# A change to a kernel

A Trainium2 kernel in raw Bass. Each change is traced through the code before it is run; then its result is given, and at the end why.

## The inputs

The reference program's inputs, by name, type and shape:

~~~text
L0_attn_x: float32 [32, 256, 128]
L0_attn_Wkqv: float32 [16, 128, 264]
L0_attn_bkqv: float32 [16, 264]
L0_attn_Wp: float32 [128, 128]
L0_attn_bp: float32 [128]
L0_ffn_gate_w: float32 [16, 128]
L0_ffn_e_bias: float32 [16]
L0_ffn_gate_proj: float32 [16, 64, 128]
L0_ffn_up_proj: float32 [16, 64, 128]
L0_ffn_down_proj: float32 [16, 128, 64]
L0_ffn_shared_gate_w: float32 [64, 128]
L0_ffn_shared_up_w: float32 [64, 128]
L0_ffn_shared_down_w: float32 [128, 64]
L1_attn_wq: float32 [128, 128]
L1_attn_wk: float32 [128, 128]
L1_attn_wv: float32 [128, 128]
L1_attn_wo: float32 [128, 128]
L1_ffn_w1: float32 [128, 512]
L1_ffn_b1: float32 [512]
L1_ffn_w2: float32 [512, 128]
L1_ffn_b2: float32 [128]
~~~

## The kernel

This version passes the check below. Parts that the changes do not touch are left out, as marked.

~~~python
from contextlib import ExitStack
import concourse.bass as bass
from concourse import mybir
ALU = mybir.AluOpType
ACT = mybir.ActivationFunctionType
F32 = mybir.dt.float32
BF16 = mybir.dt.bfloat16
F32R = mybir.dt.float32r
AX_X = mybir.AxisListType.X
P = 128
H = 16
DH = P // H
N = 256
TB = N // P
VW = DH + 1
LN_EPS = 1e-5
E = 16
# ... lines 18 to 25 left out
CHUNK = 512
TC = CHUNK // P
WIDTH = 512
WB = WIDTH // P
# ... lines 30 to 32 left out
C_IDENT, C_MASK, C_ZSUM, C_LAST, C_WIDTH = 0, P, 2 * P, 3 * P, 4 * P
R_BP, R_EB, R_B2, R_WIDTH = 0, P, P + E, 2 * P + E
ROWS = 32
def after(engine, semaphore, count):
    if isinstance(count, int) and count <= 0:
        return
    engine.wait_ge(semaphore, count)
# ... lines 40 to 43 left out
class Names:
    def __init__(self, nc, stack):
        self.nc, self.stack = nc, stack
    def sb(self, name, shape, dt=F32):
        return self.stack.enter_context(self.nc.sbuf_tensor(name, shape, dt))
    def ps(self, name, shape, dt=F32):
        return self.stack.enter_context(self.nc.psum_tensor(name, shape, dt))
    def sem(self, name):
        return self.stack.enter_context(self.nc.semaphore(name))
def load_and_fold(nc, io, keep, tiles):
    with ExitStack() as stack:
        m = Names(nc, stack)
# ... lines 56 to 62 stand in the diff
        gate_rows = m.sb("gate_rows", [P, PAIRS, P])
# ... lines 64 to 72 left out
        eps = m.sb("eps_attn", [P, 1])
        bank = [m.ps(f"prep{i}", [P, 512]) for i in range(8)]
        ident_in, consts_in = m.sem("ident_in"), m.sem("consts_in")
        small_in, late_in = m.sem("small_in"), m.sem("late_in")
# ... lines 77 to 82 left out
        stats_done, var_done, std_done, inverted = m.sem("stats_done0"), m.sem("var_done0"), m.sem("std_done0"), m.sem("inverted0")
        bank_full, read_by_dve, read_by_act = m.sem("bank_full"), m.sem("read_by_dve"), m.sem("read_by_act")
        jobs = []
        DVE_COPY, ACT_COPY, ROUND, FOLD = range(4)
        def job(kind, parts, cols, items, dst):
            jobs.append((kind, parts, cols, items, dst))
        def transposes(kind, sources, dst, parts=P):
            items = [(slice(P * i, P * i + s.shape[0]), s, None) for i, s in enumerate(sources)]
            cols = P * len(sources) if sources[0].shape[0] == P else sources[0].shape[0]
            job(kind, parts, cols, items, dst)
        zsum = consts[:, C_ZSUM:C_ZSUM + P]
# ... lines 94 to 101 left out
        turned = len(jobs)
# ... lines 103 to 105 left out
                (keep.fold_hi[:, 4 * g:4 * g + 4, :], keep.fold_lo[:, 4 * g:4 * g + 4, :]))
# ... lines 107 to 113 stand in the diff
                transposes(ROUND, [rows[:, j, :] for j in range(j0, j0 + 4)], tuple(t[:, j0:j0 + 4, :] for t in pair))
# ... lines 115 to 117 left out
        down = down_cols[:, 0:E, :].rearrange("p (j e) i -> p j (e i)", e=2)
# ... lines 119 to 126 left out
        with nc.Block() as block:
            @block.sync
            def _(sp):
# ... lines 130 to 132 left out
                sp.dma_start(wkqv[:, 0:4, :], w[:, 0:4, :]).then_inc(wkqv_in[0], 16)
                row = lambda name: io[name].rearrange("(a n) -> a n", a=1)
                for dst, src in (
                    (bq_rows[:, :], io["L0_attn_bkqv"][:, P:2 * P]),
                    (bv_row[:, :].rearrange("a (h e) -> a h e", h=H),
                     io["L0_attn_bkqv"][:, 2 * P:2 * P + DH].rearrange("(a h) e -> a h e", a=1)),
# ... lines 139 to 145 stand in the diff
                    sp.dma_start(wkqv[:, 4 * g:4 * g + 4, :], w[:, 4 * g:4 * g + 4, :]).then_inc(wkqv_in[g], 16)
# ... lines 147 to 149 left out
                sp.dma_start(shared_rows[0:INTER, :], io["L0_ffn_shared_gate_w"]).then_inc(gate_in, 16)
# ... lines 151 to 156 left out
                for dst, src in (
# ... lines 158 to 162 left out
                    (keep.wp[:, :], io["L0_attn_Wp"]),
# ... lines 164 to 170 stand in the diff
                nc.gpsimd.memset(ones_row[:, :], 1.0).then_inc(ones_set, 1)
                for g in range(H // 4):
                    flat = lambda part: part[:, 4 * g:4 * g + 4, :].rearrange("p a b -> p (a b)")
                    pool.wait_ge(read_by_act, by_act(turned + g))
# ... lines 175 to 180 left out
            def _(pe):
                pe.wait_ge(ident_in, 16)
                pe.wait_ge(consts_in, 16)
# ... lines 184 to 190 stand in the diff
                        pe.wait_ge(ones_set, 1)
# ... lines 192 to 244 left out
            def _(dve):
# ... lines 246 to 250 left out
                def aggregates(some):
                    dve.wait_ge(stats_done, some[-1] + 1)
                    for t in some:
                        v.bn_aggr(keep.mv[:, t, :], keep.stats[:, t, :]).then_inc(var_done, 1)
# ... lines 255 to 258 left out
                for n, (kind, parts, cols, items, dst) in enumerate(jobs):
# ... lines 260 to 266 stand in the diff
                    if kind in (ACT_COPY, FOLD):
# ... lines 268 to 290 left out
        std, eps = m.sb(f"std_{name}", [P, tiles]), m.sb(f"eps_{name}", [P, 1])
# ... lines 292 to 295 left out
            def _(act):
                act.wait_ge(eps_set, 1)
                nc.scalar.activation(std[:, :], keep.mv[:, :, 1], ACT.Sqrt, bias=eps[:, 0:1]).then_inc(std_done, 1)
            @block.vector
            def _(dve):
                nc.vector.memset(eps[:, :], LN_EPS).then_inc(eps_set, 1)
                dve.wait_ge(std_done, 1)
                nc.vector.reciprocal(keep.rstd[:, :], std[:, :]).then_inc(inverted, 1)
                dve.wait_ge(inverted, 1)
                nc.vector.scalar_tensor_tensor(out=keep.shift[:, :], in0=keep.mv[:, :, 0], scalar=-1.0,
                                               in1=keep.rstd[:, :], op0=ALU.mult, op1=ALU.mult)
def causal_attention(nc, keep, batches):
    pairs = batches // 2
    PT = 2 * TB
# ... lines 310 to 320 left out
        xh = m.sb("xh0", [P, PT, P])
        xTs = m.sb("xTs0", [P, W2])
# ... lines 323 to 336 left out
        part_stats = m.sb("part_stats0", [P, PT, 6])
        part_mv = m.sb("part_mv0", [P, PT, 2])
# ... lines 339 to 341 left out
        o_ps = m.ps("o_ps0", [P, 512])
        misc = m.ps("misc0", [P, 512])
        set_up, cleared, stats_done = m.sem("set_up"), m.sem("cleared"), m.sem("stats_done1")
        v_cleared, var_done, mv_kept = m.sem("v_cleared0"), m.sem("var_done1"), m.sem("mv_kept1")
        xh_done, xh_turned, xTs_done = m.sem("xh_done"), m.sem("xh_turned"), m.sem("xTs_done")
# ... lines 347 to 351 left out
        o_copied, o_turned, rec_done, attn_done = m.sem("o_copied"), m.sem("o_turned"), m.sem("rec_done"), m.sem("attn_done")
        attn_turned, attnT_done, proj_ready, res_done = m.sem("attn_turned"), m.sem("attnT_done"), m.sem("proj_ready"), m.sem("res_done")
# ... lines 354 to 435 left out
        def pe_turn_attn(pe, p):
            pe.wait_ge(attn_done, (p + 1) * PT)
            for t in range(PT):
                last = nc.tensor.transpose(misc[:, t * P:(t + 1) * P], attn[:, t, :], keep.ident)
            last.then_inc(attn_turned, 1)
        def pe_project(pe, p):
            pe.wait_ge(attnT_done, p + 1)
            for t in range(PT):
                last = nc.tensor.matmul(misc[:, t * P:(t + 1) * P], attnT[:, t * P:(t + 1) * P], keep.wp[:, :],
                                        start=True, stop=True)
            last.then_inc(proj_ready, 1)
# ... lines 447 to 470 left out
        def act_attnT(act, p):
            act.wait_ge(attn_turned, p + 1)
            after(act, proj_ready, p)
            nc.scalar.copy(attnT[:, :], misc[:, :]).then_inc(attnT_done, 1)
# ... lines 475 to 527 left out
        def dve_copy_o(dve, p, g):
            dve.wait_ge(pv_done, (p * GROUPS + g + 1) * 2)
            after(dve, o_turned, p * PT)
            nc.vector.tensor_copy(o[:, :, g, :], o_ps[:, :].rearrange("p (a n) -> p a n", a=2)).then_inc(o_copied, 1)
# ... lines 532 to 540 left out
        def dve_residual(dve, p):
            dve.wait_ge(proj_ready, p + 1)
            dve.wait_ge(bp_added, p + 1)
            xs = keep.x[:, bass.ds(p * PT, PT), :]
            nc.vector.tensor_tensor(xs, misc[:, :].rearrange("p (t d) -> p t d", t=PT), xs, ALU.add
                                    ).then_inc(res_done, 1)
        def dve_stats(p):
            for t in range(PT):
                nc.vector.bn_stats(part_stats[:, t, :], keep.x[:, p * PT + t, :]).then_inc(stats_done, 1)
        def dve_aggregate(p):
            for t in range(PT):
                nc.vector.bn_aggr(part_mv[:, t, :], part_stats[:, t, :]).then_inc(var_done, 1)
        def dve_keep_moments(p):
            nc.vector.tensor_copy(keep.mv[:, bass.ds(p * PT, PT), :], part_mv[:, :, :]).then_inc(mv_kept, 1)
        def over_turns(engine, body):
            turns = pairs // 2
            def turn(r, first, last):
                for i in range(2):
                    body(2 * r + i, i, first and i == 0, last and i == 1)
# ... lines 560 to 565 left out
        END = pairs - 1
# ... lines 567 to 699 left out
def over_pairs(engine, pairs, body):
    body(0, True)
    if pairs > 1:
        body(1, False)
    if pairs > 2:
        with engine.Fori(2, pairs) as p:
            body(p, False)
# ... lines 707 to 713 left out
def moe(nc, keep, tiles):
    chunks = tiles // TC
    pairs = chunks // 2
# ... lines 717 to 719 left out
    RING, LAG, PIECE, XRING = 3, 2, 2, 4
# ... lines 721 to 732 left out
    with ExitStack() as stack:
        m = Names(nc, stack)
        xh = m.sb("xh1", [P, 2, TC, P])
        xTs = m.sb("xTs1", [P, XRING, CHUNK])
# ... lines 737 to 762 left out
        part_stats = m.sb("part_stats1", [P, TC, 6])
        part_mv = m.sb("part_mv1", [P, TC, 2])
# ... lines 765 to 767 left out
        y_ps = m.ps("y_ps", [P, 512])
        xh_done, xh_turned, xTs_done = m.sem("xh_done1"), m.sem("xh_turned1"), m.sem("xTs_done1")
# ... lines 770 to 776 left out
        down_done, res_done, stats_done = m.sem("down_done"), m.sem("res_done2"), m.sem("stats_done2")
        var_done, ahead_done = m.sem("var_done2"), m.sem("ahead_done")
# ... lines 779 to 931 left out
        def dve_residual(dve, c):
            dve.wait_ge(down_done, (c + 1) * BLOCKS)
            xs = keep.x[:, c * TC:(c + 1) * TC, :]
            nc.vector.tensor_tensor(xs, y_ps[:, :].rearrange("p (t d) -> p t d", t=TC), xs, ALU.add).then_inc(res_done, 1)
        def dve_stats(dve, c):
            dve.wait_ge(res_done, c + 1)
            for t in range(TC):
                nc.vector.bn_stats(part_stats[:, t, :], keep.x[:, c * TC + t, :]).then_inc(stats_done, 1)
        def dve_aggregate(dve, c):
            dve.wait_ge(stats_done, (c + 1) * TC)
            for t in range(TC):
                nc.vector.bn_aggr(keep.mv[:, c * TC + t, :], part_stats[:, t, :]).then_inc(var_done, 1)
        with nc.Block() as block:
# ... lines 945 to 1043 left out
            def _(dve):
# ... lines 1045 to 1074 left out
                        dve_route(dve, of_pair, part)
# ... lines 1076 to 1082 stand in the diff
    PITCH = 64
# ... lines 1084 to 1089 left out
    TURN = 3
    PRODUCTS = (0, 1, 2, 3)
    ROWS_BY_SCALAR = (0, 3)
# ... lines 1093 to 1098 stand in the diff
        xTs = m.sb("xTs3", [P, N])
# ... lines 1100 to 1108 left out
        rec = m.sb("rec3", [P, TB, H])
# ... lines 1110 to 1117 stand in the diff
        r_ps = [m.ps(f"r_ps{n}", [P, 512]) for n in range(2)]
# ... lines 1119 to 1122 left out
        inverse = spread(256, 128, "p (a j s h) -> p a j s h", a=2, s=2, h=H)
# ... lines 1124 to 1130 stand in the diff
        sides_done, inverse_done, masked_done, far_done = S_("sides_done"), S_("inverse_done"), S_("masked_done"), S_("far_done")
        inv_hi_done, rows_done, rows_turned, rowsT_done = S_("inv_hi_done"), S_("rows_done"), S_("rows_turned"), [S_(f"rowsT_done{n}") for n in range(2)]
        pair_ready, dist_done, u_done = S_("pair_ready"), S_("dist_done"), S_("u_done")
        raised = S_("raised")
# ... lines 1135 to 1140 stand in the diff
            return (i * HP + p) % RING
# ... lines 1142 to 1145 left out
        def pe_turn_x(pe, b):
            pe.wait_ge(xh_done, (b + 1) * TB)
# ... lines 1148 to 1152 left out
            last.then_inc(xh_turned, 1)
        def pe_qkv(pe, b, j):
            pe.wait_ge(xT_done, b + 1)
# ... lines 1156 to 1158 left out
                             stop=True).then_inc(qkv_ready, 1)
# ... lines 1160 to 1165 stand in the diff
                    at = (side * TB + j) * P
# ... lines 1167 to 1169 left out
        def pe_pairs(pe, b, p, i):
            pe.wait_ge(rowsT_done[p % 2], b * (HP // 2) + p // 2 + 1)
# ... lines 1172 to 1182 left out
        def pe_values(pe, b, g, i):
            pe.wait_ge(w_done, b * HP + 2 * g + 2)
            if g == 0:
# ... lines 1186 to 1191 stand in the diff
                    at = q % 2 * W2 + j * N
# ... lines 1193 to 1196 left out
        def pe_turn_o(pe, b, j, i, users):
            pe.wait_ge(o_copied, (b + 1) * 2)
            pe.wait_ge(hi_done, users * TB)
            pe.wait_ge(qkv_taken, users * TB)
            after(pe, attn_done, b * TB + j)
            for g in range(GROUPS):
                last = nc.tensor.transpose(misc[:, g * P:(g + 1) * P], o[:, i, g, j * P:(j + 1) * P], keep.ident)
            last.then_inc(o_turned, 1)
        def pe_turn_attn(pe, b):
            pe.wait_ge(attn_done, (b + 1) * TB)
            for j in range(TB):
                last = nc.tensor.transpose(misc[:, j * P:(j + 1) * P], attn[:, j, :], keep.ident)
            last.then_inc(attn_turned, 1)
        def pe_project(pe, b):
            pe.wait_ge(attnT_done, b + 1)
            for j in range(TB):
# ... lines 1213 to 1218 stand in the diff
                t = b * TB + j
                nc.scalar.activation(xh[:, j, :], keep.x[:, t, :], ACT.Identity, bias=keep.shift_col(t),
                                     scale=keep.rstd_col(t)).then_inc(xh_done, 1)
        def act_xT(act, b):
            act.wait_ge(xh_turned, b + 1)
            after(act, qkv_ready, b * TB)
            nc.scalar.copy(xTs[:, :], misc[:, 0:N]).then_inc(xT_done, 1)
# ... lines 1226 to 1255 left out
        def act_weights(act, b, p, i, logarithm):
            pair = u[:, slot(i, p), :]
            whole = p in PRODUCTS
            if logarithm:
                act.wait_ge(sum_done, b * HP + p + 1)
                nc.scalar.activation(pair, pair, ACT.Ln, bias=1.0 if whole else 0.0).then_inc(ln_done, 1)
            else:
                act.wait_ge(ln_done, b * HP + p + 1)
                nc.scalar.activation(pair, pair, ACT.Exp, scale=-1.0 if whole else -2.0).then_inc(w_done, 1)
        def act_attnT(act, b):
# ... lines 1266 to 1271 stand in the diff
        def pool_product(pool, b, p, i):
            pool.wait_ge(u_done, b * HP + p + 1)
            before = spare_user(b, p)
# ... lines 1275 to 1338 left out
        def dve_copy_o(dve, b, n, i):
            dve.wait_ge(pv_done, b * GROUPS + 2 * n + 2)
            after(dve, o_turned, (b - TURN + 1) * TB)
            nc.vector.tensor_copy(o[:, i, 2 * n:2 * n + 2, :], o_ps[:, :].rearrange("p (g n) -> p g n", g=2)
                                  ).then_inc(o_copied, 1)
        def dve_normalise(dve, b, j):
# ... lines 1345 to 1352 left out
        def dve_residual(dve, b):
            dve.wait_ge(proj_ready, b + 1)
# ... lines 1355 to 1378 stand in the diff
        with nc.Block() as block:
            @block.tensor
            def _(pe):
# ... lines 1382 to 1384 left out
# ... lines 1385 to 1391 stand in the diff
                            pe_pairs(pe, *following, i if p + 1 < HP else (i + 1) % TURN)
# ... lines 1393 to 1405 left out
                        if two_before:
# ... lines 1407 to 1410 left out
                            if p == PROJECT_AT:
                                pe_project(pe, b - 2)
# ... lines 1413 to 1429 stand in the diff
# ... lines 1430 to 1432 left out
# ... lines 1433 to 1443 stand in the diff
                    if one_after:
                        act_xT(act, b + 1)
                    for p in range(0, HP, 2):
                        if one_before:
# ... lines 1448 to 1455 stand in the diff
                            act_attnT(act, b - 2)
                        if one_after and p == 4:
# ... lines 1458 to 1468 stand in the diff
# ... lines 1469 to 1471 left out
# ... lines 1472 to 1479 stand in the diff
                        pool_sum(pool, b, p, i)
                over_batches(pool, body)
            @block.vector
            def _(dve):
# ... lines 1484 to 1488 left out
# ... lines 1489 to 1519 stand in the diff
                            dve_normalise(dve, b - 2, p - BACK_AT - 1)
# ... lines 1521 to 1525 left out
                        following = next_pair(b, p, one_after)
# ... lines 1527 to 1662 stand in the diff
        self.mv = m.sb("mv", [P, tiles, 2])
# ... lines 1664 to 1666 left out
        self.ident_f = m.sb("ident", [P, P])
# ... lines 1668 to 1674 stand in the diff
# ... lines 1675 to 1683 left out
    def rstd_col(self, t):
        return self.rstd[:, bass.ds(t, 1)] if not isinstance(t, int) else self.rstd[:, t:t + 1]
def two_blocks(nc, io, out, batches, stop=9):
    tiles = batches * TB
    with ExitStack() as stack:
        keep = Kept(Names(nc, stack), tiles)
        with ExitStack() as first:
# ... lines 1691 to 1694 left out
            if stop >= 2:
                rstd_of_all(nc, keep, tiles, "moe")
# ... lines 1697 to 1706 stand in the diff
            @block.sync
            def _(sp):
                y = out.rearrange("b (j p) d -> p (b j) d", p=P)
                sp.dma_start(y, keep.x[:, :, :]).then_inc(stored, 16)
                sp.wait_ge(stored, 16)
# ... lines 1712 to 1734 left out
    io = {name: nc.dram_tensor(name, a.shape, mybir.dt.from_np(a.dtype), kind="ExternalInput").ap()
          for name, a in arrays.items()}
# ... lines 1737 to 1741 left out
~~~

## The check

Each version is built for the chip and then run in the instruction-level simulator with its race detector on. The run must end, and the outputs must be finite and agree with the reference within bounds. A version can fail by a data race, a semaphore race, a deadlock, NaN or inf, wrong values, a read of memory that it has not written, or a refusal by the build. The simulator fills memory that was never written with NaN and refuses most reads of bytes that still belong to an earlier tile.

## Change 1, to the kernel above

~~~diff
--- before.py
+++ after.py
@@ -56,7 +56,6 @@
         consts = m.sb("consts_sb", [P, C_WIDTH])
         wkqv = m.sb("wkqv", [P, H, 2 * P + DH])
         bq_rows = m.sb("bq_rows", [H, P])
-        b1_rows = m.sb("b1_rows", [WB, P])
         bias_row = m.sb("bias_row", [1, R_WIDTH])
         bv_row = m.sb("bv_row", [1, P])
         ones_row = m.sb("ones_row", [1, P])
@@ -107,7 +106,6 @@
         job(DVE_COPY, P, P, [(slice(0, P), zsum, wkqv[:, :, 2 * P:2 * P + DH]),
                              (slice(0, P), consts[0:1, C_LAST:C_LAST + P], bv_row[:, :])], keep.wv0[:, :])
         job(DVE_COPY, P, R_WIDTH, [(slice(0, R_WIDTH), ones_row[:, :], bias_row[:, :])], keep.biases[:, :])
-        transposes(DVE_COPY, [b1_rows[:, :]], keep.b1T[:, :])
         gates = len(jobs)
         for rows, pair in ((gate_rows, keep.gateT), (up_rows, keep.upT)):
             for j0 in (0, 4):
@@ -139,7 +137,6 @@
                     (bias_row[:, R_BP:R_BP + P], row("L0_attn_bp")),
                     (bias_row[:, R_EB:R_EB + E], row("L0_ffn_e_bias")),
                     (bias_row[:, R_B2:R_B2 + P], row("L1_ffn_b2")),
-                    (b1_rows[:, :], io["L1_ffn_b1"].rearrange("(w p) -> w p", p=P)),
                 ):
                     sp.dma_start(dst, src).then_inc(small_in, 16)
                 for g in range(1, H // 4):
@@ -164,7 +161,7 @@
                 ):
                     sp.dma_start(dst, src).then_inc(late_in, 16)
                 sp.wait_ge(late_in, 16 * 6)
-                sp.wait_ge(small_in, 16 * 6)
+                sp.wait_ge(small_in, 16 * 5)
             @block.gpsimd
             def _(pool):
                 nc.gpsimd.memset(eps[:, :], LN_EPS).then_inc(eps_set, 1)
@@ -184,7 +181,7 @@
                 for n, (kind, parts, cols, items, dst) in enumerate(jobs):
                     i = n % 8
                     if n == 0:
-                        pe.wait_ge(small_in, 16 * 6)
+                        pe.wait_ge(small_in, 16 * 5)
                     elif n < turned:
                         pe.wait_ge(wkqv_in[(n - 1) // 2], 16)
                     elif n == biased:
@@ -260,7 +257,7 @@
                     i = n % 8
                     if n == turned:
                         stats(range(0, tiles // 2))
-                    if n == turned + H // 4 + 3:
+                    if n == turned + H // 4 + 2:
                         stats(range(tiles // 2, tiles))
                         aggregates(range(0, tiles // 2))
                         aggregates(range(tiles // 2, tiles))
@@ -1076,7 +1073,7 @@
                 dve_residual(dve, chunks - 1)
                 dve_stats(dve, chunks - 1)
                 dve_aggregate(dve, chunks - 1)
-def hyperbolic_attention(nc, keep, batches):
+def hyperbolic_attention_and_mlp(nc, io, keep, y_dram, batches):
     GROUP = 4
     GROUPS = H // GROUP
     HP = H // 2
@@ -1093,6 +1090,8 @@
     EARLY_ROWS = 5
     VALUES_AT = (2, 3, 4, 5)
     BACK_AT, ATTN_AT, PROJECT_AT = 4, 6, 7
+    TURN_X4_AT, HIDDEN_AT = 2, 3
+    HW = WB // 2
     with ExitStack() as stack:
         m = Names(nc, stack)
         xh = m.sb("xh3", [P, TB, P])
@@ -1110,8 +1109,21 @@
         attn = m.sb("attn3", [P, TB, P])
         attnT = m.sb("attnT3", [P, N])
         twos = m.sb("twos", [P, 4])
-        part_stats = m.sb("part_stats3", [P, TB, 6])
-        part_mv = m.sb("part_mv3", [P, TB, 2])
+        part_stats = m.sb("part_stats3", [P, TURN, TB, 6])
+        part_mv = m.sb("part_mv3", [P, TURN, TB, 2])
+        eps = m.sb("eps4", [P, 1])
+        std4 = m.sb("std4", [P, TURN, TB])
+        rstd4 = m.sb("rstd4", [P, TURN, TB])
+        xh4 = m.sb("xh4", [P, TURN, TB, P])
+        xT4 = m.sb("xT4", [P, N])
+        hidden = m.sb("hidden", [P, WB, N])
+        w1_rows = m.sb("w1_rows", [P, WIDTH])
+        w1 = m.sb("w1", [P, WIDTH])
+        w2 = m.sb("w2", [P, WB, P])
+        b1_row = m.sb("b1_row", [1, WIDTH])
+        zsum = m.sb("zsum4", [P, P])
+        last_row = m.sb("last_row4", [1, P])
+        ones_row = m.sb("ones_row4", [1, P])
         d_ps = m.ps("d_ps", [P, 2 * W2])
         i_ps = m.ps("i_ps", [P, 2 * W2])
         o_ps = m.ps("o_ps3", [P, 512])
@@ -1124,7 +1136,7 @@
         far = spread(384, 64, "p (a j h) -> p a j h", a=2, h=H)
         S_ = m.sem
         zeroed, v_cleared, stats_done = S_("zeroed"), S_("v_cleared"), S_("stats_done3")
-        var_done, mv_kept = S_("var_done3"), S_("mv_kept3")
+        var_done = S_("var_done3")
         xh_done, xh_turned, xT_done, qkv_ready = S_("xh_done3"), S_("xh_turned3"), S_("xT_done3"), S_("qkv_ready")
         hi_done, qkv_taken = S_("hi_done"), S_("qkv_taken")
         norm2_done, split_done, gap_done = S_("norm2_done"), S_("split_done"), S_("gap_done")
@@ -1135,6 +1147,10 @@
         prod_done, root_done, sum_done, ln_done, w_done, pv_done = S_("prod_done"), S_("root_done"), S_("sum_done3"), S_("ln_done"), S_("w_done"), S_("pv_done3")
         o_copied, o_turned, rec_done, attn_done = S_("o_copied3"), S_("o_turned3"), S_("rec_done3"), S_("attn_done3")
         attn_turned, attnT_done, proj_ready, res_done = S_("attn_turned3"), S_("attnT_done3"), S_("proj_ready3"), S_("res_done3")
+        weights_in, w1_ready, w1_folded, rows_set = S_("weights_in4"), S_("w1_ready"), S_("w1_folded"), S_("rows_set4")
+        std4_done, rstd4_done, xh4_done, x4_turned = S_("std4_done"), S_("rstd4_done"), S_("xh4_done"), S_("x4_turned")
+        xT4_done, h_ready, relu_done = S_("xT4_done"), S_("h_ready"), S_("relu_done")
+        y_ready, y_done, y_stored = S_("y_ready"), S_("y_done"), S_("y_stored")
         def spare_user(b, p):
             return (b, p - SPARE) if p >= SPARE else (b - 1, p + SPARE if p + SPARE < HP else p)
         def slot(i, p):
@@ -1160,6 +1176,7 @@
         def pe_turn_rows(pe, b, p):
             if p == 0:
                 pe.wait_ge(rows_done, b + 1)
+                after(pe, relu_done, 2 * (b - 4))
             after(pe, rowsT_done[p % 2], b * (HP // 2) + p // 2)
             for side in range(2):
                 for j in range(TB):
@@ -1186,6 +1203,8 @@
                 pe.wait_ge(qkv_taken, (b + 1) * TB)
             if g % 2 == 0:
                 after(pe, o_copied, b * 2 + g // 2)
+            if g == 0:
+                after(pe, y_done, b - 3)
             for j in range(TB):
                 for q in range(GROUP):
                     out = o_ps[q * ROWS:(q + 1) * ROWS, (g % 2) * N:(g % 2 + 1) * N]
@@ -1213,6 +1232,41 @@
                 last = nc.tensor.matmul(misc[:, N + j * P:N + (j + 1) * P], attnT[:, j * P:(j + 1) * P],
                                         keep.qkvoT[:, 3, :], start=True, stop=True)
             last.then_inc(proj_ready, 1)
+        def pe_fold_w1(pe):
+            pe.wait_ge(weights_in, 16 * 5)
+            nc.tensor.matmul(o_ps[:, :], zsum[:, :], w1_rows[:, :], start=True, stop=False)
+            nc.tensor.matmul(o_ps[:, :], last_row[:, :], b1_row[:, :], start=False, stop=True).then_inc(w1_ready, 1)
+        def pe_turn_x4(pe, b, i, rows_read):
+            pe.wait_ge(xh4_done, (b + 1) * TB)
+            pe.wait_ge(rowsT_done[0], rows_read)
+            after(pe, relu_done, 2 * b)
+            for j in range(TB):
+                last = nc.tensor.transpose(r_ps[0][:, j * P:(j + 1) * P], xh4[:, i, j, :], keep.ident)
+            last.then_inc(x4_turned, 1)
+        def pe_hidden(pe, b, half, rows_read):
+            if half == 0:
+                pe.wait_ge(w1_folded, 1)
+            pe.wait_ge(xT4_done, b + 1)
+            if half == 0:
+                pe.wait_ge(rowsT_done[1], rows_read)
+                after(pe, relu_done, 2 * b - 1)
+            for n in range(HW):
+                w = half * HW + n
+                last = nc.tensor.matmul(r_ps[1 - half][:, n * N:(n + 1) * N], w1[:, w * P:(w + 1) * P], xT4[:, :], start=True,
+                                        stop=True)
+            last.then_inc(h_ready, 1)
+        def pe_y(pe, b, copies):
+            pe.wait_ge(o_copied, copies)
+            pe.wait_ge(relu_done, 2 * (b + 1))
+            after(pe, y_done, b)
+            for j in range(TB):
+                out = o_ps[:, N + j * P:N + (j + 1) * P]
+                nc.tensor.matmul(out, ones_row[:, :], keep.biases[0:1, R_B2:R_B2 + P], start=(j == 0), stop=False,
+                                 skip_group_check=True)
+                for w in range(WB):
+                    last = nc.tensor.matmul(out, hidden[:, w, j * P:(j + 1) * P], w2[:, w, :], start=False,
+                                            stop=(w == WB - 1), skip_group_check=True)
+            last.then_inc(y_ready, 1)
         def act_norm(act, b):
             after(act, xh_turned, b)
             for j in range(TB):
@@ -1266,6 +1320,22 @@
             act.wait_ge(attn_turned, b + 1)
             after(act, proj_ready, b)
             nc.scalar.copy(attnT[:, :], misc[:, 0:N]).then_inc(attnT_done, 1)
+        def act_fold_w1(act):
+            act.wait_ge(w1_ready, 1)
+            act.wait_ge(rows_set, 3)
+            nc.scalar.copy(w1[:, :], o_ps[:, :]).then_inc(w1_folded, 1)
+        def act_std4(act, b, i):
+            act.wait_ge(var_done, (b + 1) * TB)
+            nc.scalar.activation(std4[:, i, :], part_mv[:, i, :, 1], ACT.Sqrt, bias=eps[:, 0:1]).then_inc(std4_done, 1)
+        def act_xT4(act, b):
+            act.wait_ge(x4_turned, b + 1)
+            after(act, h_ready, 2 * b)
+            nc.scalar.copy(xT4[0:P - 1, :], r_ps[0][0:P - 1, 0:N]).then_inc(xT4_done, 1)
+        def act_relu(act, b, half):
+            act.wait_ge(h_ready, 2 * b + half + 1)
+            after(act, y_ready, b)
+            dst = hidden[:, half * HW:(half + 1) * HW, :].rearrange("p w n -> p (w n)")
+            nc.scalar.activation(dst, r_ps[1 - half][:, :], ACT.Relu).then_inc(relu_done, 1)
         def pool_sum(pool, b, p, i):
             pool.wait_ge(root_done, b * HP + p + 1)
             nc.gpsimd.tensor_tensor(u[:, slot(i, p), :], u[:, slot(i, p), :], spare[:, p % SPARE, :], ALU.add).then_inc(sum_done, 1)
@@ -1355,24 +1425,38 @@
             xs = keep.x[:, bass.ds(b * TB, TB), :]
             nc.vector.tensor_tensor(xs, misc[:, N:2 * N].rearrange("p (t d) -> p t d", t=TB), xs, ALU.add
                                     ).then_inc(res_done, 1)
-        def dve_stats(b):
+        def dve_stats(b, i):
             for j in range(TB):
-                nc.vector.bn_stats(part_stats[:, j, :], keep.x[:, b * TB + j, :]).then_inc(stats_done, 1)
-        def dve_aggregate(b):
+                nc.vector.bn_stats(part_stats[:, i, j, :], keep.x[:, b * TB + j, :]).then_inc(stats_done, 1)
+        def dve_aggregate(b, i):
             for j in range(TB):
-                nc.vector.bn_aggr(part_mv[:, j, :], part_stats[:, j, :]).then_inc(var_done, 1)
-        def dve_keep_moments(b):
-            nc.vector.tensor_copy(keep.mv[:, bass.ds(b * TB, TB), :], part_mv[:, :, :]).then_inc(mv_kept, 1)
+                nc.vector.bn_aggr(part_mv[:, i, j, :], part_stats[:, i, j, :]).then_inc(var_done, 1)
+        def dve_rstd4(dve, b, i):
+            dve.wait_ge(std4_done, b + 1)
+            nc.vector.reciprocal(rstd4[:, i, :], std4[:, i, :]).then_inc(rstd4_done, 1)
+        def dve_norm4(dve, b, i):
+            dve.wait_ge(rstd4_done, b + 1)
+            after(dve, x4_turned, b - TURN + 1)
+            for j in range(TB):
+                nc.vector.tensor_scalar(xh4[:, i, j, :], keep.x[:, b * TB + j, :], part_mv[:, i, j, 0:1], rstd4[:, i, j:j + 1],
+                                        ALU.subtract, ALU.mult).then_inc(xh4_done, 1)
+        def dve_y(dve, b):
+            dve.wait_ge(y_ready, b + 1)
+            xs = keep.x[:, bass.ds(b * TB, TB), :]
+            nc.vector.tensor_tensor(xs, o_ps[:, N:2 * N].rearrange("p (t d) -> p t d", t=TB), xs, ALU.add
+                                    ).then_inc(y_done, 1)
         def over_batches(engine, body):
             def turn(r, some):
                 for i in range(some):
                     b = TURN * r + i
                     known = isinstance(b, int)
-                    body(b, i, not known or b >= 1, not known or b >= 2, not known or b >= 3, not known or b + 1 < batches,
-                         not known or b + 2 < batches)
+                    before = lambda n: not known or b >= n
+                    behind = lambda n: not known or b + n < batches
+                    body(b, i, before(1), before(2), before(3), before(4), before(5), behind(1), behind(2))
             whole = batches // TURN
-            turn(0, TURN)
-            with engine.Fori(1, whole) as r:
+            for r in range(2):
+                turn(r, TURN)
+            with engine.Fori(2, whole) as r:
                 turn(r, TURN)
             turn(whole, batches % TURN)
         END = batches - 1
@@ -1385,7 +1469,8 @@
                 for p in range(EARLY_ROWS):
                     pe_turn_rows(pe, 0, p)
                 pe_pairs(pe, 0, 0, 0)
-                def body(b, i, one_before, two_before, three_before, one_after, two_after):
+                pe_fold_w1(pe)
+                def body(b, i, one_before, two_before, three_before, four_before, five_before, one_after, two_after):
                     for p in range(HP):
                         following = next_pair(b, p, one_after)
                         if following:
@@ -1413,17 +1498,47 @@
                         if one_after:
                             for r in {6: (2,), 7: (4,)}.get(p, ()):
                                 pe_turn_rows(pe, b + 1, r)
+                        if four_before and p == TURN_X4_AT:
+                            pe_turn_x4(pe, b - 4, (i - 4) % TURN, (b + 1) * (HP // 2))
+                        if four_before and p == HIDDEN_AT:
+                            for half in range(2):
+                                pe_hidden(pe, b - 4, half, (b + 1) * (HP // 2))
+                        if four_before and p == HP - 1:
+                            pe_y(pe, b - 4, 2 * b)
                 over_batches(pe, body)
-                def finish(b):
-                    after(pe, res_done, b)
-                    for j in range(TB):
-                        pe_turn_o(pe, b, j, b % TURN, batches)
-                    pe_turn_attn(pe, b)
-                    pe_project(pe, b)
-                finish(END - 1)
+                after(pe, res_done, END - 1)
+                def turn_o(b, j):
+                    pe_turn_o(pe, b, j, b % TURN, batches)
+                def hidden_of(b):
+                    for half in range(2):
+                        pe_hidden(pe, b, half, batches * (HP // 2))
+                def turn_x4(b):
+                    pe_turn_x4(pe, b, b % TURN, batches * (HP // 2))
+                copies = 2 * batches
+                for j in range(TB):
+                    turn_o(END - 1, j)
+                turn_x4(END - 3)
+                pe_turn_attn(pe, END - 1)
+                hidden_of(END - 3)
+                pe_project(pe, END - 1)
+                pe_y(pe, END - 3, copies - 2)
+                after(pe, y_done, END - 2)
                 for g in range(GROUPS):
                     pe_values(pe, END, g, END % TURN)
-                finish(END)
+                after(pe, res_done, END)
+                turn_o(END, 0)
+                turn_x4(END - 2)
+                turn_o(END, 1)
+                pe_turn_attn(pe, END)
+                hidden_of(END - 2)
+                pe_project(pe, END)
+                turn_x4(END - 1)
+                pe_y(pe, END - 2, copies)
+                hidden_of(END - 1)
+                turn_x4(END)
+                pe_y(pe, END - 1, copies)
+                hidden_of(END)
+                pe_y(pe, END, copies)
             @block.scalar
             def _(act):
                 act_norm(act, 0)
@@ -1433,11 +1548,12 @@
                 for j in range(TB):
                     act_hi(act, 0, j)
                 copy_rows(act, 0, ROWS_BY_SCALAR[0], 0)
+                act_fold_w1(act)
                 def weights(b, i, p):
                     for logarithm in (True, False):
                         for n in range(2):
                             act_weights(act, b, p + n, i, logarithm)
-                def body(b, i, one_before, two_before, three_before, one_after, two_after):
+                def body(b, i, one_before, two_before, three_before, four_before, five_before, one_after, two_after):
                     copy_rows(act, b, ROWS_BY_SCALAR[1], i)
                     if one_before:
                         nc.scalar.preload_act_table_set("natural_log_exp_and_others")
@@ -1448,8 +1564,15 @@
                             weights(b - 1, (i - 1) % TURN, p)
                         if one_after and p in (0, 2):
                             act_hi(act, b + 1, p // 2)
+                        if four_before and p == 0:
+                            act_xT4(act, b - 4)
+                        if four_before and p == 2:
+                            for half in range(2):
+                                act_relu(act, b - 4, half)
                         if two_after and p == 4:
                             act_norm(act, b + 2)
+                    if three_before:
+                        act_std4(act, b - 3, i)
                     for p in range(HP):
                         act_roots(act, b, p, i)
                         if two_before and p == 5:
@@ -1458,11 +1581,27 @@
                             copy_rows(act, b + 1, ROWS_BY_SCALAR[0], (i + 1) % TURN)
                 over_batches(act, body)
                 nc.scalar.preload_act_table_set("natural_log_exp_and_others")
-                act_attnT(act, END - 1)
+                act_xT4(act, END - 3)
                 for p in range(0, HP, 2):
                     weights(END, END % TURN, p)
+                    if p == 0:
+                        for half in range(2):
+                            act_relu(act, END - 3, half)
+                        act_attnT(act, END - 1)
                 nc.scalar.preload_act_table_set("sqrt_and_others")
+                for b in (END - 2, END - 1):
+                    act_std4(act, b, b % TURN)
+                act_xT4(act, END - 2)
                 act_attnT(act, END)
+                for half in range(2):
+                    act_relu(act, END - 2, half)
+                act_xT4(act, END - 1)
+                for half in range(2):
+                    act_relu(act, END - 1, half)
+                act_std4(act, END, END % TURN)
+                act_xT4(act, END)
+                for half in range(2):
+                    act_relu(act, END, half)
             @block.gpsimd
             def _(pool):
                 nc.gpsimd.memset(rows[:, :, :, :, :].bitcast(F32), 0.0).then_inc(v_cleared, 1)
@@ -1472,8 +1611,11 @@
                 nc.gpsimd.memset(rows[:, 1, :, :, NORM_Q:NORM_Q + 2].bitcast(F32), 1.0).then_inc(zeroed, 1)
                 nc.gpsimd.memset(v[:, :, :, :, DH:VW], 1.0).then_inc(zeroed, 2)
                 nc.gpsimd.memset(twos[:, :], 2.0).then_inc(v_cleared, 1)
+                nc.gpsimd.memset(eps[:, :], LN_EPS).then_inc(rows_set, 1)
+                nc.gpsimd.memset(xT4[:, :], 1.0).then_inc(rows_set, 1)
+                nc.gpsimd.memset(ones_row[:, :], 1.0).then_inc(rows_set, 1)
                 pool.wait_ge(v_cleared, 3)
-                def body(b, i, one_before, two_before, three_before, one_after, two_after):
+                def body(b, i, one_before, two_before, three_before, four_before, five_before, one_after, two_after):
                     for p in PRODUCTS:
                         pool_product(pool, b, p, i)
                     for p in range(HP):
@@ -1489,31 +1631,34 @@
                 for p in (1, 2):
                     copy_rows(dve, 0, p, 0)
                 dve_distances(dve, 0, 0, 0)
-                def body(b, i, one_before, two_before, three_before, one_after, two_after):
+                def body(b, i, one_before, two_before, three_before, four_before, five_before, one_after, two_after):
                     for p in range(HP):
                         if p == 3 and three_before:
                             dve.wait_ge(res_done, b - 2)
                         if p == 4 and three_before:
                             dve.wait_ge(stats_done, (b - 2) * TB)
-                        if p == 5 and three_before:
-                            dve.wait_ge(var_done, (b - 2) * TB)
                         dve_ratio(dve, b, p, i)
                         if p == 0 and three_before:
                             dve_residual(dve, b - 3)
+                        if p == 0 and five_before:
+                            dve_y(dve, b - 5)
                         for r in {0: (4,), 1: (5, 6), 2: (7,)}.get(p, ()):
                             copy_rows(dve, b, r, i)
                         if p == 3 and three_before:
-                            dve_stats(b - 3)
+                            dve_stats(b - 3, i)
                         if p == 4 and three_before:
-                            dve_aggregate(b - 3)
+                            dve_aggregate(b - 3, i)
                         if p == 5 and three_before:
-                            dve_keep_moments(b - 3)
+                            dve_rstd4(dve, b - 3, i)
+                        if p == 6 and three_before:
+                            dve_norm4(dve, b - 3, i)
                         if one_before and p == 4:
                             dve_copy_o(dve, b - 1, 0, (i - 1) % TURN)
                         if one_after:
                             if p in (2, 4):
                                 dve_lo(dve, b + 1, p // 2 - 1, (i + 1) % TURN)
                             if p == 4:
+                                after(dve, relu_done, 2 * (b - 4) + 1)
                                 dve_features(dve, b + 1)
                                 dve_features_end(dve, b + 1)
                         if two_before and BACK_AT + 1 <= p < BACK_AT + 1 + TB:
@@ -1527,136 +1672,47 @@
                         if following:
                             dve_distances(dve, *following, i if p + 1 < HP else (i + 1) % TURN)
                 over_batches(dve, body)
+                last = lambda b: b % TURN
+                def dve_moments(b):
+                    dve.wait_ge(res_done, b + 1)
+                    dve_stats(b, last(b))
+                    dve.wait_ge(stats_done, (b + 1) * TB)
+                    dve_aggregate(b, last(b))
+                dve_y(dve, END - 4)
                 dve_residual(dve, END - 2)
-                dve.wait_ge(res_done, END - 1)
-                dve_stats(END - 2)
-                dve.wait_ge(stats_done, (END - 1) * TB)
-                dve_aggregate(END - 2)
-                dve.wait_ge(var_done, (END - 1) * TB)
-                dve_keep_moments(END - 2)
-                for b in (END - 1, END):
-                    if b == END:
-                        for n in range(2):
-                            dve_copy_o(dve, b, n, b % TURN)
-                    for j in range(TB):
-                        dve_normalise(dve, b, j)
-                    dve_residual(dve, b)
-                    dve.wait_ge(res_done, b + 1)
-                    dve_stats(b)
-                    dve.wait_ge(stats_done, (b + 1) * TB)
-                    dve_aggregate(b)
-                    dve.wait_ge(var_done, (b + 1) * TB)
-                    dve_keep_moments(b)
-def mlp(nc, io, keep, y_dram, tiles):
-    pairs = tiles // (2 * TC)
-    chunks = 2 * pairs
-    with ExitStack() as stack:
-        m = Names(nc, stack)
-        xh = m.sb("xh4", [P, 2, TC, P])
-        xTs = m.sb("xTs4", [P, 2, CHUNK])
-        hidden = m.sb("hidden", [P, 2, WB, CHUNK])
-        y = m.sb("y_rows", [P, 2, TC, P])
-        w1 = m.sb("w1", [P, WIDTH])
-        w2 = m.sb("w2", [P, WB, P])
-        x_ps = m.ps("x_ps4", [P, 512])
-        h_ps = [m.ps(f"h_ps{i}", [P, 512]) for i in range(4)]
-        y_ps = [m.ps(f"y_ps4{i}", [P, 512]) for i in range(2)]
-        xh_done, xh_turned, xT_done = m.sem("xh_done4"), m.sem("xh_turned4"), m.sem("xT_done4")
-        h_ready, relu_done = m.sem("h_ready"), m.sem("relu_done")
-        y_ready, bias_added, y_done = m.sem("y_ready"), m.sem("bias_added"), m.sem("y_done")
-        weights_in = m.sem("weights_in4")
-        stored = [m.sem(f"y_stored{i}") for i in range(2)]
-        with nc.Block() as block:
-            @block.tensor
-            def _(pe):
-                def turn(c, i):
-                    pe.wait_ge(xh_done, (c + 1) * TC)
-                    after(pe, xT_done, c)
-                    for t in range(TC):
-                        last = nc.tensor.transpose(x_ps[:, t * P:(t + 1) * P], xh[:, i, t, :], keep.ident)
-                    last.then_inc(xh_turned, 1)
-                def up(c, i, first):
-                    pe.wait_ge(xT_done, c + 1)
-                    for w in range(WB):
-                        if not (first and i == 0):
-                            pe.wait_ge(relu_done, (c - 1) * WB + w + 1)
-                        nc.tensor.matmul(h_ps[w][:, :], w1[:, w * P:(w + 1) * P], xTs[:, i, :], start=True,
-                                         stop=True).then_inc(h_ready, 1)
-                def down(c, i):
-                    after(pe, y_done, c - 1)
-                    for w in range(WB):
-                        pe.wait_ge(relu_done, c * WB + w + 1)
-                        for t in range(TC):
-                            last = nc.tensor.matmul(y_ps[i][:, t * P:(t + 1) * P], hidden[:, i, w, t * P:(t + 1) * P],
-                                                    w2[:, w, :], start=(w == 0 and t == 0),
-                                                    stop=(w == WB - 1), skip_group_check=True)
-                    last.then_inc(y_ready, 1)
-                pe.wait_ge(weights_in, 32)
-                def body(p, first):
-                    for i in range(2):
-                        c = 2 * p + i
-                        turn(c, i)
-                        if not (first and i == 0):
-                            down(c - 1, 1 - i)
-                        up(c, i, first)
-                over_pairs(pe, pairs, body)
-                down(chunks - 1, 1)
-            @block.scalar
-            def _(act):
-                def body(p, first):
-                    for i in range(2):
-                        c = 2 * p + i
-                        act.wait_ge(xh_turned, c + 1)
-                        if not first:
-                            act.wait_ge(h_ready, (c - 1) * WB)
-                        nc.scalar.copy(xTs[:, i, :], x_ps[:, :]).then_inc(xT_done, 1)
-                        for w in range(WB):
-                            act.wait_ge(h_ready, c * WB + w + 1)
-                            if not first:
-                                act.wait_ge(y_ready, c - 1)
-                            nc.scalar.activation(hidden[:, i, w, :], h_ps[w][:, :], ACT.Relu,
-                                                 bias=keep.b1T[:, w:w + 1]).then_inc(relu_done, 1)
-                over_pairs(act, pairs, body)
-            @block.vector
-            def _(dve):
-                b2 = keep.biases[:, R_B2:R_B2 + P].unsqueeze(1).to_broadcast([P, TC, P])
-                def norm(c, i):
-                    after(dve, xh_turned, c - 1)
-                    for t in range(TC):
-                        n = c * TC + t
-                        nc.vector.tensor_scalar(xh[:, i, t, :], keep.x[:, n, :], keep.mv[:, n, 0:1],
-                                                keep.rstd_col(n), ALU.subtract, ALU.mult).then_inc(xh_done, 1)
-                def finish(p, i, first):
-                    c = 2 * p + i
-                    if not first and not (isinstance(p, int) and p == 0):
-                        dve.wait_ge(stored[i], 16 * p)
-                    nc.vector.tensor_tensor(y[:, i, :, :], keep.x[:, bass.ds(c * TC, TC), :], b2,
-                                            ALU.add).then_inc(bias_added, 1)
-                    dve.wait_ge(bias_added, c + 1)
-                    dve.wait_ge(y_ready, c + 1)
-                    nc.vector.tensor_tensor(y[:, i, :, :], y_ps[i][:, :].rearrange("p (t d) -> p t d", t=TC),
-                                            y[:, i, :, :], ALU.add).then_inc(y_done, 1)
-                def body(p, first):
-                    norm(2 * p, 0)
-                    if not first:
-                        finish(p - 1, 1, False)
-                    norm(2 * p + 1, 1)
-                    finish(p, 0, first)
-                over_pairs(dve, pairs, body)
-                finish(pairs - 1, 1, pairs == 1)
+                dve_moments(END - 2)
+                for j in range(TB):
+                    dve_normalise(dve, END - 1, j)
+                dve_residual(dve, END - 1)
+                dve_moments(END - 1)
+                dve_y(dve, END - 3)
+                for n in range(2):
+                    dve_copy_o(dve, END, n, last(END))
+                for b in (END - 2, END - 1):
+                    dve_rstd4(dve, b, last(b))
+                    dve_norm4(dve, b, last(b))
+                for j in range(TB):
+                    dve_normalise(dve, END, j)
+                dve_residual(dve, END)
+                dve_moments(END)
+                dve_y(dve, END - 2)
+                dve_rstd4(dve, END, last(END))
+                dve_norm4(dve, END, last(END))
+                dve_y(dve, END - 1)
+                dve_y(dve, END)
             @block.sync
             def _(sp):
-                sp.dma_start(w1[:, :], io["L1_ffn_w1"]).then_inc(weights_in, 16)
+                row = lambda ap: ap.rearrange("(a n) -> a n", a=1)
+                sp.dma_start(w1_rows[:, :], io["L1_ffn_w1"]).then_inc(weights_in, 16)
+                sp.dma_start(zsum[:, :], io["consts"][:, C_ZSUM:C_ZSUM + P]).then_inc(weights_in, 16)
+                sp.dma_start(last_row[:, :], io["consts"][0:1, C_LAST:C_LAST + P]).then_inc(weights_in, 16)
+                sp.dma_start(b1_row[:, :], row(io["L1_ffn_b1"])).then_inc(weights_in, 16)
                 sp.dma_start(w2[:, :, :], io["L1_ffn_w2"].rearrange("(w p) d -> p w d", p=P)).then_inc(weights_in, 16)
-                dram = y_dram.rearrange("b (j p) d -> p (b j) d", p=P)
-                def body(p, first):
-                    for i in range(2):
-                        c = 2 * p + i
-                        sp.wait_ge(y_done, c + 1)
-                        sp.dma_start(dram[:, bass.ds(c * TC, TC), :], y[:, i, :, :]).then_inc(stored[i], 16)
-                over_pairs(sp, pairs, body)
-                for i in range(2):
-                    sp.wait_ge(stored[i], 16 * pairs)
+                y = y_dram.rearrange("b (j p) d -> p (b j) d", p=P)
+                for b in range(batches):
+                    sp.wait_ge(y_done, b + 1)
+                    sp.dma_start(y[:, b * TB:(b + 1) * TB, :], keep.x[:, b * TB:(b + 1) * TB, :]).then_inc(y_stored, 16)
+                sp.wait_ge(y_stored, 16 * batches)
 class Kept:
     def __init__(self, m, tiles):
         self.x = m.sb("x", [P, tiles, P])
@@ -1668,7 +1724,6 @@
         self.ident = self.ident_f[:, :]
         self.biases = m.sb("biases", [P, R_WIDTH])
         self.qkvoT = m.sb("qkvoT", [P, 4, P])
-        self.b1T = m.sb("b1T", [P, WB])
     def first_block(self, m):
         self.mask = m.sb("mask", [P, N])
         self.fold_hi = m.sb("fold_hi", [P, H, P], F32R)
@@ -1697,10 +1752,7 @@
                 moe(nc, keep, tiles)
         if stop >= 3:
             rstd_of_all(nc, keep, tiles, "hyp")
-            hyperbolic_attention(nc, keep, batches)
-        if stop >= 4:
-            rstd_of_all(nc, keep, tiles, "mlp")
-            mlp(nc, io, keep, out, tiles)
+            hyperbolic_attention_and_mlp(nc, io, keep, out, batches)
             return
         stored = stack.enter_context(nc.semaphore("stored"))
         with nc.Block() as block:
~~~

### Trace

1. The hunks, in order.
 - `load_and_fold`: `b1_rows`, its job and its DMA go. `small_in` waits go from 6 to 5 DMAs. The stats trigger moves from `turned + H // 4 + 3` to `+ 2`.
 - Attention signature, `HIDDEN_AT`, and buffers: `part_stats`, `part_mv` get a slot dim of 3. New: `std4`, `rstd4`, `xh4`, `xT4`, `hidden`, `w1*`, `w2`, `b1_row`, `zsum4`, `last_row4`, `ones_row4`, `eps4`.
 - Semaphores: `mv_kept` goes, fourteen come.
 - PE: waits in `pe_turn_rows` and `pe_values`; new fold, turn, hidden and y on `o_ps` and `r_ps`.
 - ACT: fold copy, `act_std4`, `act_xT4`, `act_relu`. DVE: rstd4, norm4, y.
 - `over_batches` peels two turns; bodies and tails are rewritten; `mlp`, `b1T` and one `rstd_of_all` go. SP loads weights and stores per batch.

2. Fold counts. The DMA list was bq, bv, bp, eb, b2, b1; five remain, and both waits say `16 * 5`. After `turned` come 4 fold jobs, wv0 and biases, so `gates = turned + 6`, which is the new `turned + H // 4 + 2`; the old one was 7. Bank use `n % 8` shifts for the gate jobs. The helper bodies such as `by_act` are left out. `biased` is also defined out of sight; the biases job itself keeps its index.

3. PSUM space. `d_ps` and `i_ps` take 2 banks each if `W2` is 512, `o_ps` 1, `misc` 1, `r_ps` 2: eight, with no new tensor. SBUF grows by about 3 + 1 + 4 + 2 + 2 + 2 + 2 + 1.5 KiB; the total cannot be formed.

4. Is the bias fold right? `zsum` times `w1_rows` starts the bank, then `last_row` times `b1_row` accumulates, as the wv0 job does with the same constants. `act_xT4` copies `[0:P - 1]`, leaving row 127 at the memset 1.0, so row 127 of `w1` adds b1. Writers: `weights_in` gets five DMAs, 80, matching `16 * 5`. `rows_set` reaches 3 before ACT increments `w1_folded`, which `pe_hidden` waits for, so `xT4` and `ones_row` are written before PE reads them. `eps` is covered by the same ACT wait.

5. Does `pe_values(0, 0)` overwrite `o_ps` under the fold copy? It waits for `w_done`, raised by ACT instructions behind the `act_fold_w1` copy. ScalarE's queue is strict FIFO by the Trainium skill's PSUM page, so the copy comes first.

6. `o_ps` in body b. Values of b-1 run at p = 2..5. `pe_y(b - 4)` at p = 7 waits `o_copied >= 2 * b`, all copies through b-1. At body b+1, DVE runs `dve_y(b - 4)` at p = 0, and `pe_values(b, 0)` waits `y_done >= b - 3`, exactly that y. First trip: body 4 makes y 0, body 5 adds it, values(4) waits for 1. No bank overlap.

7. Written-bits. Both j groups share the bank. Only j = 0's ones matmul has `start`; it clears the bank over all four quadrants (M = 128), as the Trainium skill's PSUM page gives. The j = 1 ones matmul then finds clear bits and overwrites columns 384..511. The other half has already been copied. The sum is b2 plus four w products.

8. `r_ps`. `pe_turn_x4(b - 4)` waits for `rowsT_done[0] >= (b + 1) * 4`, all four even rows of b copied, and `relu_done >= 2 * (b - 4)`. Half 0 writes `r_ps[1]` after `rowsT_done[1]` and the previous half-0 relu (`2b - 1`). Half 1 writes `r_ps[0]` after `xT4_done`, so the transpose has been read. Rows of b+1 wait `relu_done >= 2 * (b - 3)`, both relus of b-4. DVE features wait `2 * (b - 4) + 1`, freeing `r_ps[1]` only; whether `spread` lies there is left out, though the count fits it.

9. Slots. Batch b-3 has slot `i`, b-4 has `(i - 4) % 3`; body 4 (i = 1) gives slot 0 for batch 0. `xh4` reuse by batch n waits `x4_turned >= n - 2`, so n-3 is turned. `std4` reuse: `act_std4` waits for `var_done` of its batch, raised by DVE after its older reciprocal. `part_mv` reuse against ACT's read: DVE already waited for `std4_done` of n-3. `norm4` reads `part_mv` after `std4_done`, which itself followed `var_done`; the removed p = 5 wait is replaced by that chain. `hidden` waits `y_ready >= b`; `xT4` waits `h_ready >= 2b`.

10. Cycle in a middle body? ACT does weights pairs 0,1, `act_xT4`, weights 2,3, relus, the rest, then `act_std4`. PE does values 0 then the turn at p = 2, values 1 then hidden at p = 3: values 1 needs pairs 2,3, which ACT issues before the relu. `act_std4` needs aggregates at DVE p = 4, issued before DVE's relu-gated features. DVE waits for std only at p = 5, after `dve_ratio(b, 5)`. PE needs DVE's copies of rows 5..7 at p = 1, 2, with their printed DVE work earlier. The turn placement of rows 5..7 and the ring length are left out; no printed line closes a cycle.

11. Loop edges. Peeling r = 0, 1 covers b = 0..5, so `five_before` is true for every symbolic b >= 6. The existing `two_after` treatment is unchanged. `after` skips nonpositive integers, as at b = 3.

12. Tail, with E = END. The body has finished `pe_y(E-4)`, residual(E-3), norm4(E-3). PE turns o(E-1), x4(E-3), attn(E-1), hidden(E-3), project(E-1), y(E-3): ACT supplies `act_xT4(E-3)`, weights 0, relus, `act_attnT(E-1)` in that order. DVE gives y(E-4), residual and moments(E-2), normalise, residual(E-1), y(E-3); PE's `y_done >= E-2` is then met. Values(E) g = 2 needs the first copy, DVE's next work.

13. Then turn_o(E,0), turn_x4(E-2): DVE norms E-2 and E-1 after ACT's two stds. turn_o(E,1) needs normalise(E,0), which follows. ACT's xT4(E-2), attnT(E), relus(E-2) match PE's turn_attn, hidden, project. turn_x4(E-1) needs those relus; relu(E-1) needs y(E-2), issued before hidden(E-1). std4(E) follows, then norm4(E), turn_x4(E), y(E-1), hidden(E), relu(E), y(E). No wait points backwards.

14. Store. SP waits `y_done >= b + 1` and stores x of b; norm and residual readers of that x are earlier on DVE. The shared `y_stored` is waited for only at its full `16 * batches`.

15. Operands: `tensor_scalar` takes two F32 `[P,1]` scalars and no PSUM; relu reads 512 fp32 of one bank; Pool touches only SBUF.

16. Weighing: the riskiest access is y sharing `o_ps` with the values, closed by `after(pe, y_done, b - 3)` and the `o_copied` wait. SBUF total and hidden scratch lines remain the doubt. The forecast is a pass.

Verdict before the run: it passes the check (chance of passing: 80 in 100).

### Result

The version passed the check. It also gave the right result on a Trainium2 chip.

## Why change 1 passed

A near version failed with a data race:

~~~text
PsumBankConflict: PSUM bank conflict (core 0): DVE READ(o_ps3) and the earlier PE WRITE(o_ps3) both use PSUM bank 4, partitions 0-31, and nothing orders them: the earlier instruction is PE instruction #11662 and engine DVE is only synchronized with PE instructions through #11657.
Prior Instruction I-14755 :  PE Matmult out=[dt.float32@o_ps3_set:[[512, 32], [1, 256]]] in=[dt.float32@u_set+8448:[[12288, 128], [1, 256]], dt.float32@v3_set+1536:[[3072, 128], [1, 32]]] start_tensor_calc=False stop_tensor_calc=True tile_size=(128, 32) tile_position=(0, 0) 
[cut]
~~~

From that version to this one:

~~~diff
--- before.py
+++ after.py
@@ -1523,4 +1523,5 @@
                 pe_project(pe, END - 1)
                 pe_y(pe, END - 3, copies - 2)
+                after(pe, y_done, END - 2)
                 for g in range(GROUPS):
                     pe_values(pe, END, g, END % TURN)
~~~

The easiest place to break is the tail, where y and the values share the one-bank `o_ps`. There PE issues `pe_y(pe, END - 3, copies - 2)` and then `pe_values(pe, END, ...)`. `dve_y(dve, END - 3)` reads columns 256 to 511, while even groups write columns 0 to 255.

The wait inside `pe_values`, `after(pe, y_done, b - 3)`, asks at b = END for END - 3 increments: y through END - 4. That suits the loop, where the last y issued before values(b) is b - 4. The tail has issued one more, so `after(pe, y_done, END - 2)` is what makes PE wait for y(END - 3) to be read.

The near version lacks only that line. Its message shows a DVE read of `o_ps3` against a PE write of [1, 256] from offset 0, partitions 0-31, reading `v3_set`: a values matmul of an even group. DVE was synchronized through #11657, the write is #11662. The DVE instruction is not named; it is likely `dve_y(dve, END - 3)`.

The message and the Trainium skill's PSUM page decide alike: two engines on one bank and 32-partition quadrant need ordering, even at disjoint columns.

The trace in hindsight. The forecast was right. Step 12 comes nearest: it notes that PE's `y_done >= E-2` is met, but only as a deadlock check, without saying what it protects. Step 16 is false for the tail: "closed by `after(pe, y_done, b - 3)` and the `o_copied` wait". At b = END that wait covers y only through END - 4; y(END - 3) needs `after(pe, y_done, END - 2)`. Step 6's numbers hold for the loop only. Steps 2, 8 and 10 rested on left-out lines (`by_act`, where `spread` lies, the ring and row order), and step 3 on an unformed SBUF total; the pass settles these doubts for the build and the simulator.

To carry over. When a loop's stages are unrolled into a tail that reorders them, recount each wait that guards a shared PSUM bank against the last user issued before it there; a count right in the loop may be one short, even where the columns are disjoint.
